# A change to a kernel

A Trainium2 kernel in raw Bass. Each change is traced through the code before it is run; then its result is given, and at the end why.

## The inputs

From the reference program:

~~~python
kernel_name = 'mk_flamingo_gated_d1_seqx_r4_1268f4'
~~~

The reference program's inputs, by name, type and shape:

~~~text
x: float32 [32, 112, 256]
ctx_1024: float32 [32, 375, 256]
g_xattn: float32 [1]
g_ffn: float32 [1]
L0_xattn_ln_m_g: float32 [256]
L0_xattn_ln_m_b: float32 [256]
L0_xattn_ln_l_g: float32 [256]
L0_xattn_ln_l_b: float32 [256]
L0_xattn_Wq: float32 [256, 1024]
L0_xattn_Wkv: float32 [256, 2048]
L0_xattn_Wout: float32 [1024, 256]
L0_ffn_gate_w: float32 [256, 8]
L0_ffn_w1: float32 [8, 256, 1024]
L0_ffn_b1: float32 [8, 1024]
L0_ffn_w2: float32 [8, 1024, 256]
L0_ffn_b2: float32 [8, 256]
~~~

## The kernel

This version passes the check below. Parts that the changes do not touch are left out, as marked.

~~~python
import concourse.bass as bass
from concourse import mybir
from contextlib import ExitStack
F32 = mybir.dt.float32
F32R = mybir.dt.float32r
F16 = mybir.dt.float16
I32 = mybir.dt.int32
U32 = mybir.dt.uint32
ALU = mybir.AluOpType
ACT = mybir.ActivationFunctionType
AX = mybir.AxisListType
NB, LQ, LC, D = 32, 112, 375, 256
H, DH = 16, 64
LK = LC + LQ
LKP = LK + LK % 2
KD = D // 128
CT, CP = 3, LC // 3
NP = H // 2
KT = 4
INNER = H * DH
E, TOPK, F = 8, 2, 1024
EPS = 1e-5
ROWS = 256
TILES = (NB * LQ * TOPK + E * (ROWS - 1)) // ROWS
X_SCALE = 1024.0
P_SHIFT = 14 * 0.6931471805599453
V_SCALE = 2.0 ** -23
PS = 4
# ... lines 29 to 35 stand in the diff
def is_batch(b):
    return 0 <= b < NB
def units_of(t):
    b, j = span(t)
# ... lines 40 to 49 stand in the diff
def attention(nc, x, ctx_in, g_x, ln_m_g, ln_m_b, ln_l_g, ln_l_b, wq, wkv, wout, gate_w, x2_out, xn_out, top_v, top_i, ident, w1, w2, peaks):
    with ExitStack() as st:
        sb = lambda name, shape, dt=F32: st.enter_context(nc.sbuf_tensor(name, shape, dt))
        sem = lambda name: st.enter_context(nc.semaphore(name))
        bank = lambda name: st.enter_context(nc.psum_tensor(name, [128, 512], F32))
        wkv_hi = sb("wkv_hi", [128, KD, 2 * INNER], F16)
        wkv_lo = sb("wkv_lo", [128, KD, 2 * INNER], F16)
        wq_hi = sb("wq_hi", [128, KD, INNER], F16)
        wq_lo = sb("wq_lo", [128, KD, INNER], F16)
        wout_hi = sb("wout_hi", [128, NP, D], F16)
        wout_lo = sb("wout_lo", [128, NP, D], F16)
        gate_sb = sb("gate_sb", [128, KD, E])
        affine = sb("affine", [128, 4, KD])
# ... lines 63 to 69 left out
        scale_i = sb("att_scale_i", [128, 2, 4], I32)
        scale = scale_i[:, 0].bitcast(F32)
        inverse = scale_i[:, 1].bitcast(F32)
        undo = sb("att_undo", [128, 6])
        ctx_sb = sb("ctx_sb", [128, 2, CT, D])
        x_sb = sb("x_sb", [128, 2, D])
# ... lines 76 to 82 stand in the diff
        kv_hi = sb("kv_hi", [128, 2, KD, LKP], F16)
        kv_lo = sb("kv_lo", [128, 2, KD, LKP], F16)
        q_hi = sb("q_hi", [128, NP, LQ], F32R)
        q_lo = sb("q_lo", [128, NP, LQ], F32R)
        k_hi = sb("k_hi", [128, NP, LKP], F32R)
        k_lo = sb("k_lo", [128, NP, LKP], F32R)
        v_sb = sb("v_sb", [128, 2, KT, H, 2, DH], F16)
        p_f = sb("p_f", [128, 2, 2, 512])
        p_parts = sb("p_parts", [128, PS, 2, 2, 512], F16)
        pt_sb = sb("pt_sb", [128, PS, 16 * LQ + 16], F16)
        neg_max = sb("neg_max", [128, 2, 4])
        shift = sb("shift", [128, 2, 4])
        row_sum = sb("row_sum", [128, 4, 4])
        inv_sum = sb("inv_sum", [128, 4, 4])
        o_sum = sb("o_sum", [128, 2, 4, DH])
        o_f = sb("o_f", [128, 2, 4, DH])
        o_parts = sb("o_parts", [128, 2, 2, INNER], F16)
        ot_sb = sb("ot_sb", [128, 2, 16 * LQ + 16], F16)
        res_sb = sb("res_sb", [128, 2, D])
        x2_sb = sb("x2_sb", [128, 2, D])
        xn_sb = sb("xn_sb", [128, 2, D])
# ... lines 104 to 106 left out
        xnt_sb = sb("xnt_sb", [128, KD, LQ])
# ... lines 108 to 110 left out
        w_part = sb("w_part", [128, 2, 512])
        scores_ps = [bank(f"scores_ps{n}") for n in range(4)]
        proj_ps = [bank("proj_ps0"), bank("proj_ps1")]
        pv_ps = bank("pv_ps")
        tail_ps = bank("tail_ps")
        w_loaded = sem("w_loaded"); wq_loaded = sem("wq_loaded"); wout_loaded = sem("wout_loaded"); small_loaded = sem("small_loaded")
        part_loaded = sem("part_loaded"); peak_done = sem("peak_done"); set_up = sem("set_up"); tanh_done = sem("tanh_done")
        scale_step = sem("scale_step"); peaks_moved = sem("att_peaks_moved"); scales_ready = sem("att_scales_ready")
        w_high = sem("att_w_high"); w_ready = sem("w_ready"); v_cleared = sem("v_cleared")
        ctx_loaded = [sem("ctx_loaded0"), sem("ctx_loaded1")]
        res_loaded = [sem("res_loaded0"), sem("res_loaded1")]
        stats_done = sem("stats_done"); moments_done = sem("moments_done"); pool_step = sem("pool_step")
        norm_done = sem("norm_done")
        proj_done = sem("proj_done")
        kq_high = sem("kq_high"); kq_low = sem("kq_low"); v_high = sem("v_high"); v_low = sem("v_low")
        kv_affine = sem("kv_affine"); kvhi_done = sem("kvhi_done"); kvlo_done = sem("kvlo_done")
        scores_done = sem("scores_done"); max_done = sem("max_done"); bias_done = sem("bias_done"); exp_done = sem("exp_done")
        p_high = sem("p_high"); p_low = sem("p_low"); p_moved = [sem(f"p_moved{n}") for n in range(PS)]
        pv_done = sem("pv_done"); inv_done = sem("inv_done"); o_summed = sem("o_summed"); o_scaled = sem("o_scaled"); o_high = sem("o_high"); o_low = sem("o_low")
        o_moved = [sem("o_moved0"), sem("o_moved1")]
        out_done = sem("out_done"); x2_done = sem("x2_done"); stats2_done = sem("stats2_done"); rstd2_done = sem("rstd2_done")
        xn_done = sem("xn_done"); xnt_done = sem("xnt_done"); xnt_copied = sem("xnt_copied"); logits_done = sem("logits_done")
        logits_copied = sem("logits_copied"); top_done = sem("top_done"); stored = [sem("stored0"), sem("stored1")]
        block = st.enter_context(nc.Block())
        v_flat = v_sb[:, :, :, :, :, :].rearrange("p a b c e d -> p (a b c e d)").bitcast(F32)
        stage = v_flat[:, 0:KD * 2 * INNER].rearrange("p (k n) -> p k n", k=KD)
        stage_q = v_flat[:, KD * 2 * INNER:KD * 3 * INNER].rearrange("p (k n) -> p k n", k=KD)
        stage_out = v_flat[:, KD * 3 * INNER:KD * 3 * INNER + NP * D].rearrange("p (j n) -> p j n", j=NP)
        def unit_ready(kind, index):
            n = UNIT_NUMBER[kind, index]
            return n + 1, proj_ps[n % 2]
# ... lines 142 to 153 stand in the diff
                s = b % 2
                sp.dma_start(ctx_sb[0:CP, s], ctx_in[b].rearrange("(t p) d -> p t d", p=CP)).then_inc(ctx_loaded[s], 16)
                sp.dma_start(x_sb[0:LQ, s], x[b]).then_inc(ctx_loaded[s], 16)
            load(0)
            for k in range(KD):
                sp.dma_start(stage[:, k], wkv[k * 128:(k + 1) * 128]).then_inc(w_loaded, 16)
            for n, a in enumerate((ln_m_g, ln_m_b, ln_l_g, ln_l_b)):
                sp.dma_start(affine[:, n, :], a.rearrange("(k p) -> p k", p=128), allow_slow_non_contiguous=True).then_inc(small_loaded, 16)
            sp.dma_start(tanh_g[:, :], g_x.partition_broadcast(128)).then_inc(small_loaded, 16)
            sp.dma_start(gate_sb[:, :, :], gate_w.rearrange("(k p) e -> p k e", p=128)).then_inc(small_loaded, 16)
            sp.dma_start(stage_q, wq.rearrange("(k p) n -> p k n", p=128)).then_inc(wq_loaded, 16)
            sp.dma_start(stage_out, wout.rearrange("(j p) n -> p j n", p=128)).then_inc(wout_loaded, 16)
            load(1)
            for t in STEPS:
                b, j = span(t)
                for p in (t - 2, t - 1):
                    if t % 2 == 1 or not is_pair(p):
                        continue
                    s = p % PS
                    sp.wait_ge(p_low, 2 * p + 2)
                    if p >= PS:
                        sp.wait_ge(pv_done, p - PS + 1)
                    sp.dma_start_transpose(pt_sb[:, s, 0:16 * LQ].rearrange("p (n q) -> p n q", q=LQ),
                                           p_parts[0:LQ, s].rearrange("p h a n -> p (h a n)")).then_inc(p_moved[s], 16)
                ob = out_batch(t, NP + 5)
                if ob is not None:
                    s = ob % 2
                    sp.wait_ge(o_low, 4 * ob + 4)
                    if ob >= 2:
# ... lines 183 to 191 stand in the diff
                    for n, w in enumerate((w1, w2)):
                        rows = w.rearrange("e a b -> (e a) b")
                        each = rows.shape[0] // NB
# ... lines 195 to 205 stand in the diff
                    sp.dma_start(x2_out[ob], x2_sb[0:LQ, s]).then_inc(stored[s], 16)
                    sp.wait_ge(xn_done, ob + 1)
                    sp.dma_start(xn_out[ob], xn_sb[0:LQ, s]).then_inc(stored[s], 16)
            for s in stored:
                sp.wait_ge(s, NB // 2 * 32)
        @block.gpsimd
        def _(pool):
            pool.memset(ident[:, :], 0.0).then_inc(pool_step, 1)
            pool.memset(half[:, :], -0.5).then_inc(pool_step, 1)
            pool.wait_ge(pool_step, 2)
            pool.affine_select(out=ident[:, :], in_=ident[:, :], compare_op=ALU.not_equal, fill=1.0, base=0,
                               pattern=[[-1, 128]], channel_multiplier=1).then_inc(pool_step, 1)
            pool.memset(kv_f[:, :, LK:LKP], 0.0).then_inc(pool_step, 1)
            pool.memset(ones[:, :], 1.0).then_inc(pool_step, 1)
            pool.memset(moments[:, :, :], 1.0).then_inc(pool_step, 1)
            pool.memset(eps[:, :], EPS).then_inc(pool_step, 1)
            pool.wait_ge(pool_step, 7)
            pool.sem_inc(set_up, 1)
            for s in range(PS):
# ... lines 225 to 246 stand in the diff
                    pool.tensor_tensor(p_parts[0:LQ, p % PS, h, 1, 0:LK], p_f[0:LQ, p % 2, h, 0:LK], p_parts[0:LQ, p % PS, h, 0, 0:LK], ALU.subtract).then_inc(p_low, 1)
            def o_low_of(g):
                b, n = g // 4, g % 4
                pool.wait_ge(o_high, g + 1)
                pool.tensor_tensor(o_parts[0:LQ, b % 2, 1, 4 * DH * n:4 * DH * (n + 1)], o_f[0:LQ, g % 2].rearrange("p h d -> p (h d)"),
                                   o_parts[0:LQ, b % 2, 0, 4 * DH * n:4 * DH * (n + 1)], ALU.subtract).then_inc(o_low, 1)
            for t in STEPS:
                b, j = span(t)
                g = (t - LAG - 2) // 2
                if t % 2 == 0 and is_pair(t - 2):
                    p_low_of(t - 2)
                if t % 2 == 0 and 0 <= g < PAIRS // 2:
                    pool.wait_ge(o_summed, g + 1)
                    pool.wait_ge(inv_done, g + 1)
                    if g >= 2:
                        pool.wait_ge(o_high, g - 1)
# ... lines 263 to 300 stand in the diff
                    pool.wait_ge(rstd2_done, 2 * ob + 1)
                    pool.tensor_tensor(rstd2[0:LQ, 1:2], rstd2[0:LQ, 0:1], half[0:LQ, 0:1], ALU.pow).then_inc(rstd2_done, 1)
        @block.scalar
        def _(act):
            act.wait_ge(small_loaded, 16 * 6)
            act.activation(tanh_g[:, :], tanh_g[:, :], ACT.Tanh).then_inc(tanh_done, 1)
# ... lines 307 to 314 stand in the diff
                    if p >= 2:
                        act.wait_ge(p_low, 2 * (p - 2) + 2)
                n = 2 * (p % 2) + h
                act.activation(p_f[0:LQ, p % 2, h, 0:LK], scores_ps[n][0:LQ, 0:LK], ACT.Exp, bias=shift[0:LQ, p // 2 % 2, n:n + 1],
                               accum_out=row_sum[0:LQ, p // 2 % 4, n:n + 1]).then_inc(exp_done, 1)
            def p_high_of(p):
                if p >= PS:
                    act.wait_ge(p_moved[p % PS], 16 * (p // PS))
                for h in range(2):
                    act.wait_ge(exp_done, 2 * p + h + 1)
                    act.activation(p_parts[0:LQ, p % PS, h, 0, 0:LK], p_f[0:LQ, p % 2, h, 0:LK], ACT.Copy).then_inc(p_high, 1)
# ... lines 326 to 334 stand in the diff
                    act.activation(q_hi[:, 4 * n:4 * n + 4], ps[:, 0:4 * LQ].rearrange("p (m q) -> p m q", m=4), ACT.Copy,
# ... lines 336 to 362 stand in the diff
                    done, ps = unit_ready("V", t + NP)
                    act.wait_ge(proj_done, done)
                    c, half_ = j % KT, j // KT
                    rows = 128 if c < KT - 1 else LKP - 128 * (KT - 1)
                    if b in (-1, 0) and j == 0:
# ... lines 368 to 373 stand in the diff
                    p_high_of(t - 1)
        @block.vector
        def _(dve):
            dve.wait_ge(set_up, 1)
            n_step = [0]
# ... lines 379 to 382 left out
            def weight_scales():
                flat = lambda a: a.rearrange("p k n -> p (k n)")
                dve.wait_ge(small_loaded, 16 * 6)
                dve.tensor_reduce(peak[:, 3:4], affine[:, 0:4:2, :], AX.XY, ALU.max, apply_absolute_value=True)
                dve.tensor_reduce(peak[:, 4:5], affine[:, 1:4:2, :], AX.XY, ALU.max, apply_absolute_value=True)
                dve.wait_ge(w_loaded, 32)
                dve.tensor_reduce(peak[:, 0:1], flat(stage), AX.X, ALU.max, apply_absolute_value=True)
                dve.wait_ge(wq_loaded, 16)
                dve.tensor_reduce(peak[:, 1:2], flat(stage_q), AX.X, ALU.max, apply_absolute_value=True)
                dve.wait_ge(wout_loaded, 16)
                then(dve.tensor_reduce(peak[:, 2:3], flat(stage_out), AX.X, ALU.max, apply_absolute_value=True))
                dve.sem_inc(peaks_moved, 1)
                dve.wait_ge(peaks_moved, 2)
                then(dve.tensor_reduce(peak_t[:, :], tail_ps[0:5, 0:128], AX.X, ALU.max))
# ... lines 397 to 399 left out
                then(dve.tensor_copy(peak_e[:, :], tail_ps[:, 128:133]))
                then(dve.scalar_tensor_tensor(out=peak_e[:, 3:4], in0=peak_e[:, 3:4], scalar=16.0, in1=peak_e[:, 4:5], op0=ALU.mult, op1=ALU.add))
                then(dve.tensor_scalar(exponent[:, 0], peak_e[:, 0:4].bitcast(I32), 23, None, ALU.arith_shift_right))
                then(dve.tensor_scalar(exponent[:, 1], exponent[:, 0], -1.0, 268.0, ALU.mult, ALU.add))
                then(dve.tensor_scalar(exponent[:, 2], exponent[:, 1], 156.0, None, ALU.min))
                then(dve.tensor_scalar(exponent[:, 3], exponent[:, 2], -1.0, 254.0, ALU.mult, ALU.add))
                then(dve.tensor_scalar(scale_i[:, :, :], exponent[:, 2:4], float(2 ** 23), None, ALU.mult))
                dve.sem_inc(scales_ready, 1)
                then(dve.tensor_scalar(affine[:, :, :].rearrange("p a k -> p (a k)"), affine[:, :, :].rearrange("p a k -> p (a k)"), scale[:, 3:4], None, ALU.mult))
                then(dve.tensor_tensor(undo[:, 2:3], inverse[:, 3:4], inverse[:, 0:1], ALU.mult))
                then(dve.tensor_scalar(undo[:, 3:4], undo[:, 2:3], inverse[:, 2:3], 1.0 / V_SCALE, ALU.mult, ALU.mult))
                then(dve.tensor_scalar(undo[:, 4:5], undo[:, 2:3], inverse[:, 3:4], float(DH) ** -0.5, ALU.mult, ALU.mult))
                then(dve.tensor_scalar(undo[:, 0:1], undo[:, 4:5], inverse[:, 1:2], None, ALU.mult))
                dve.wait_ge(tanh_done, 1)
                then(dve.tensor_scalar(undo[:, 1:2], undo[:, 3:4], tanh_g[:, :], None, ALU.mult))
                dve.sem_inc(scales_ready, 1)
            def split_kv_weights():
# ... lines 417 to 431 stand in the diff
                dve.tensor_reduce(neg_max[0:LQ, p // 2 % 2, n:n + 1], scores_ps[n][0:LQ, 0:LK], AX.X, ALU.max, negate=True).then_inc(max_done, 1)
            def bias(p):
                n = 2 * (p % 2)
                dve.wait_ge(max_done, 2 * p + 2)
                dve.tensor_scalar(shift[0:LQ, p // 2 % 2, n:n + 2], neg_max[0:LQ, p // 2 % 2, n:n + 2], P_SHIFT, None, ALU.add).then_inc(bias_done, 1)
# ... lines 437 to 458 stand in the diff
                    dve.scalar_tensor_tensor(out=q_lo[:, 4 * n:4 * n + 4], in0=ps[:, 0:4 * LQ].rearrange("p (m q) -> p m q", m=4), scalar=undo[:, 0:1],
                                             in1=q_hi[:, 4 * n:4 * n + 4].bitcast(F32), op0=ALU.mult, op1=ALU.subtract).then_inc(kq_low, 1)
                if t % 2 == 0 and is_pair(t):
                    maximum(t, 0)
                    maximum(t, 1)
# ... lines 464 to 467 left out
                if is_pair(t + NP):
                    done, ps = unit_ready("K", t + NP)
                    dve.wait_ge(kq_high, kq_count("K", t + NP))
                    dve.tensor_tensor(k_lo[:, j], ps[:, 0:LKP], k_hi[:, j].bitcast(F32), ALU.subtract).then_inc(kq_low, 1)
                    done, ps = unit_ready("V", t + NP)
                    dve.wait_ge(v_high, t + NP + 1)
                    c, half_ = j % KT, j // KT
                    rows = 128 if c < KT - 1 else LKP - 128 * (KT - 1)
# ... lines 476 to 506 stand in the diff
                    dve.wait_ge(res_loaded[s], 16 * (ob // 2 + 1))
                    if ob >= 2:
                        dve.wait_ge(stored[s], 32 * (ob // 2))
                    dve.scalar_tensor_tensor(out=x2_sb[0:LQ, s], in0=tail_ps[0:LQ, 0:D], scalar=undo[0:LQ, 1:2], in1=res_sb[0:LQ, s],
                                             op0=ALU.mult, op1=ALU.add).then_inc(x2_done, 1)
                    dve.wait_ge(x2_done, ob + 1)
# ... lines 513 to 527 stand in the diff
                    dve.max_index(max_i[0:LQ, :], max_v[0:LQ, :], logits_sb[0:LQ, :]).then_inc(top_done, 1)
                    dve.wait_ge(top_done, 2 * ob + 2)
                    dve.tensor_copy(top_v[0:LQ, ob], max_v[0:LQ, 0:TOPK])
                    dve.tensor_copy(top_i[0:LQ, ob], max_i[0:LQ, 0:TOPK])
        @block.tensor
        def _(pe):
            pe.wait_ge(set_up, 1)
            pe.wait_ge(peaks_moved, 1)
            nc.tensor.transpose(tail_ps[0:5, 0:128], peak[:, :], ident[:, :]).then_inc(peaks_moved, 1)
            pe.wait_ge(peaks_moved, 3)
            nc.tensor.matmul(tail_ps[:, 128:133], ones[0:5, :], peak_diag[:, :], start=True, stop=True).then_inc(peaks_moved, 1)
            def take(kind, index):
                n = UNIT_NUMBER[kind, index]
                if n >= 2:
                    old, i = UNITS[n - 2]
                    if old in ("K", "Q"):
# ... lines 544 to 546 left out
                    else:
                        pe.wait_ge(kv_affine, i + 1)
                return proj_ps[n % 2]
            def three(out, lhs, rhs):
                n = 0
                for k in range(KD):
                    for a, c in ((0, 0), (0, 1), (1, 0)):
                        last = nc.tensor.matmul(out, lhs(a, k), rhs(c, k), start=(n == 0), stop=(n == 3 * KD - 1))
                        n += 1
                return last
            for t in STEPS:
                b, j = span(t)
                s1 = (b + 1) % 2
                if t % 2 == 0 and is_pair(t):
# ... lines 561 to 566 left out
                    for p in (t, t + 1):
                        for n, (qq, kk) in enumerate(((q_hi, k_hi), (q_hi, k_lo), (q_lo, k_hi))):
                            for h in range(2):
                                rows = slice(64 * h, 64 * h + 64)
                                last = nc.tensor.matmul(scores_ps[2 * (p % 2) + h][0:LQ, 0:LKP], qq[rows, p % NP], kk[rows, p % NP], start=(n == 0), stop=(n == 2))
                                if n == 2:
                                    last.then_inc(scores_done, 1)
                if is_pair(t + NP):
                    if j == 0:
                        pe.wait_ge(kvlo_done, 2 * (b + 1) + 2)
                        if b == -1:
                            pe.wait_ge(w_ready, 2)
                    ps = take("K", t + NP)
                    three(ps[:, 0:LKP], lambda a, k: (wkv_hi, wkv_lo)[a][:, k, j * 128:j * 128 + 128],
                          lambda c, k: (kv_hi, kv_lo)[c][:, s1, k]).then_inc(proj_done, 1)
                    c_, half_ = j % KT, j // KT
                    rows = 128 if c_ < KT - 1 else LKP - 128 * (KT - 1)
                    ps = take("V", t + NP)
                    three(ps[0:rows, :], lambda a, k: (kv_hi, kv_lo)[a][:, s1, k, c_ * 128:c_ * 128 + rows],
                          lambda c, k: (wkv_hi, wkv_lo)[c][:, k, INNER + half_ * 512:INNER + half_ * 512 + 512]).then_inc(proj_done, 1)
                p = t - LAG
                if is_pair(p):
                    pb, pj = span(p)
                    s, sv = p % PS, pb % 2
                    pe.wait_ge(p_moved[s], 16 * (p // PS + 1))
                    if pj == 0:
                        pe.wait_ge(v_low, NP * (pb + 1))
                    if p % 2 == 0 and p >= 2:
                        pe.wait_ge(o_summed, p // 2)
                    for h in range(2):
                        n = 2 * pj + h
                        at = 128 * (2 * (p % 2) + h)
                        block_of = lambda a, c: pt_sb[:, s, ((2 * h + a) * KT + c) * LQ:((2 * h + a) * KT + c) * LQ + 128]
                        for a, c in ((0, 0), (1, 0), (1, 1), (1, 2), (1, 3), (0, 1), (0, 2), (0, 3)):
                            if a == 0:
                                last = nc.tensor.matmul(pv_ps[:, at:at + 128], block_of(0, c), v_sb[:, sv, c, n].rearrange("p a d -> p (a d)"), start=(c == 0), stop=(c == KT - 1))
# ... lines 603 to 609 stand in the diff
                        pe.wait_ge(w_ready, 4)
                    pe.wait_ge(o_moved[s], 16 * (ob // 2 + 1))
                    if ob >= 1:
                        pe.wait_ge(logits_copied, ob)
                    for i in range(NP):
# ... lines 615 to 642 stand in the diff
                    for m in range(4):
                        i = 4 * n + m
                        last = three(ps[:, m * LQ:(m + 1) * LQ], lambda a, k: (wq_hi, wq_lo)[a][:, k, i * 128:i * 128 + 128],
                                     lambda c, k: (kv_hi, kv_lo)[c][:, s1, k, LC:LK])
                    last.then_inc(proj_done, 1)
def routed_ffn(nc, g_x, w1, b1, w2, b2, x2_in, xn_in, out, y_rows, top_v, top_i, peaks):
    NTOK = NB * TOPK
    with ExitStack() as st:
        sb = lambda name, shape, dt=F32: st.enter_context(nc.sbuf_tensor(name, shape, dt))
        sem = lambda name: st.enter_context(nc.semaphore(name))
        bank = lambda name: st.enter_context(nc.psum_tensor(name, [128, 512], F32))
        KF = F // 128
        w1_hi = sb("w1_hi", [128, KD, E, F], F16)
        w1_lo = sb("w1_lo", [128, KD, E, F], F16)
        w2_hi = sb("w2_hi", [128, KF, E, D], F16)
        w2_lo = sb("w2_lo", [128, KF, E, D], F16)
        space = sb("space", [128, NB + 4, D])
        N_HALF = 2 * TILES
# ... lines 661 to 663 left out
        x_sb = space[:, 0:4].rearrange("p (s a) d -> p s a d", s=2)
# ... lines 665 to 685 left out
        scale = scale_i[:, 0].bitcast(F32)
# ... lines 687 to 723 left out
        step = sem("step"); counted = sem("counted"); ratio_ready = sem("ratio_ready"); act_done = sem("act_done")
# ... lines 725 to 857 left out
        def _(act):
# ... lines 859 to 870 left out
            def body(t):
                if t.has(1):
                    e1 = expert(act, t, 1)
                    for m in range(4):
# ... lines 875 to 877 left out
                        for c in range(2):
                            last = act.activation(g_sb[:, m % 2, c], h_ps[m][:, c * ROWS:c * ROWS + ROWS], ACT.Gelu,
# ... lines 880 to 883 left out
        def _(dve):
# ... lines 885 to 897 left out
            L = slice(0, LQ)
# ... lines 899 to 927 left out
            for e in range(E):
                last = dve.tensor_scalar(onehot[L, e], top_f[L, :, :], float(e), None, ALU.is_equal)
# ... lines 930 to 942 left out
            for e in range(E):
                last = dve.tensor_tensor_scan(slot[L, e], ones[L, 0:NB], total[L, e], slot_start[L, e:e + 1], ALU.mult, ALU.add)
# ... lines 945 to 948 left out
            for k in range(TOPK):
                last = dve.tensor_tensor(picked[L, k], slot[L, :, :], onehot[L, :, k], ALU.mult)
            then(last)
            for k in range(TOPK):
                last = dve.tensor_reduce(slot_f[L, k], picked[L, k].rearrange("p e b -> p b e"), AX.X, ALU.add)
# ... lines 954 to 1003 left out
            def body(t):
# ... lines 1005 to 1007 left out
                if t.has(2):
                    s = t.at % 2
                    dve.wait_ge(xt_done, t(1, 3))
                    rows = xt_ps[:, :].rearrange("p (k t) -> p k t", k=KD)
# ... lines 1012 to 1037 left out
        def _(pe):
# ... lines 1039 to 1045 left out
            rows = member[0:LQ, :, :].rearrange("p e b -> p (e b)")
            nc.tensor.matmul(small_ps[0:LQ, 0:E * NB], before_me[0:LQ, 0:LQ], rows, start=True, stop=True)
            nc.tensor.matmul(small_ps[0:LQ, E * NB:2 * E * NB], ones[0:LQ, 0:LQ], rows, start=True, stop=True).then_inc(counted, 1)
            for k in range(TOPK):
                for h in range(2):
# ... lines 1051 to 1053 left out
                    for b in range(NB // 2):
                        last = nc.tensor.matmul(small_ps[:, n * N_HALF:(n + 1) * N_HALF], low_hot[0:LQ, k, h * NB // 2 + b], high_hot[0:LQ, k, h * NB // 2 + b],
# ... lines 1056 to 1061 left out
            def body(t):
                if t.has(1):
# ... lines 1064 to 1066 left out
                    for m in range(4):
                        if t.at >= 0:
                            pe.wait_ge(gelu_done, t(4, m + 1))
                        for c in range(2):
                            f = (m * 2 + c) * 128
                            for k in range(KD):
                                for n, (a, b) in enumerate(PARTS):
                                    last = nc.tensor.matmul(h_ps[m][:, c * ROWS:c * ROWS + ROWS], (w1_hi, w1_lo)[a][:, k, bass.ds(e1, 1), f:f + 128].rearrange("p o f -> p (o f)"),
                                                            (xt_hi, xt_lo)[b][:, s1, k], start=(k == n == 0), stop=(k == KD - 1 and n == 2))
                        last.then_inc(h_done, 1)
                if t.has(2):
# ... lines 1078 to 1080 left out
                    for k in range(KD):
                        for a in range(2):
                            last = nc.tensor.transpose(xt_ps[:, k * ROWS + a * 128:k * ROWS + a * 128 + 128], x_sb[:, t.at % 2, a, k * 128:k * 128 + 128], ident2[:, :])
# ... lines 1084 to 1108 left out
        peaks = st.enter_context(nc.sbuf_tensor("peaks", [128, NB, 2], F32))
# ... lines 1110 to 1116 left out
def kernel(**inputs):
# ... lines 1118 to 1123 left out
    for name in _INS:
        a = _np.ascontiguousarray(inputs[name])
        arrays[f"in_{name}_dram"] = a
        args.append(nc.dram_tensor(f"in_{name}_dram", a.shape, _mybir.dt.from_np(a.dtype), kind="ExternalInput").ap())
    for i, (shape, dtype) in enumerate(_OUTS):
        dt = _mybir.dt.from_np(_np.dtype(dtype))
        args.append(nc.dram_tensor(f"out_{i}_dram", shape, dt, kind="ExternalOutput").ap())
# ... lines 1131 to 1134 left out
~~~

## The check

Each version is built for the chip and then run in the instruction-level simulator with its race detector on. The run must end, and the outputs must be finite and agree with the reference within bounds. A version can fail by a data race, a semaphore race, a deadlock, NaN or inf, wrong values, a read of memory that it has not written, or a refusal by the build. The simulator fills memory that was never written with NaN and refuses most reads of bytes that still belong to an earlier tile. The race detector takes semaphore waits and drains, with what follows from them, as order. Queue order serves between TensorE's matmuls and transposes, except in the row-tile case below; on another engine it does not order a compute instruction's write after an earlier compute instruction's read, whatever the distance. It also counts as data races, when nothing orders them, two engines on one PSUM bank and 32-partition quadrant, reads included; two matmuls from different row tiles of one tiling mode into one bank and quadrant; and two Pool instructions in which different Q7 cores both read or both write the same 16 partitions, the cores being counted from each operand's start partition. A wait on an engine's compute instruction covers its earlier compute instructions. Most reads of SBUF or PSUM bytes last written under another tensor's name are refused, padding included.

## Change 1, to the kernel above

~~~diff
--- before.py
+++ after.py
@@ -29,7 +29,7 @@
 LAG = 4
 def span(t):
     return t // NP, t % NP
-STEPS = range(-2 * NP, NB * NP + 2 * NP + 5)
+STEPS = range(-3 * NP, NB * NP + 3 * NP)
 PAIRS = NB * NP
 def is_pair(p):
     return 0 <= p < PAIRS
@@ -40,10 +40,10 @@
     found = []
     if is_pair(t + NP):
         found += [("K", t + NP), ("V", t + NP)]
-    if j in (4, 6) and is_batch(b + 2):
-        found.append(("T", 2 * (b + 2) + (j - 4) // 2))
-    if j in (5, 7) and is_batch(b + 1):
-        found.append(("Q", 2 * (b + 1) + (j - 5) // 2))
+    if j in (2, 4) and is_batch(b + 2):
+        found.append(("T", 2 * (b + 2) + (j - 2) // 2))
+    if j in (3, 7) and is_batch(b + 1):
+        found.append(("Q", 2 * (b + 1) + (j - 3) // 4))
     return found
 UNITS = [u for t in STEPS for u in units_of(t)]
 UNIT_NUMBER = {u: n for n, u in enumerate(UNITS)}
@@ -76,7 +76,7 @@
         norm_sb = sb("norm_sb", [128, CT + 1, D])
         stats = sb("stats", [128, CT + 1, 6])
         moments = sb("moments", [128, CT + 1, 2])
-        rstd = sb("rstd", [128, 4 * (CT + 1)])
+        rstd = sb("rstd", [128, 2, CT + 1])
         half = sb("half", [128, CT + 1])
         eps = sb("eps", [128, CT + 1])
         kv_f = sb("kv_f", [128, KD, LKP])
@@ -142,12 +142,15 @@
         def kq_count(kind, index):
             if kind == "K":
                 b, j = span(index)
-                return 10 * b + j + 1 + (1 if j >= 6 else 0)
+                return 10 * b + j + 1 + (1 if j >= 4 else 0)
             b, h = index // 2, index % 2
-            return 10 * b + (7 if h == 0 else 10)
+            return 10 * b + (5 if h == 0 else 10)
         def out_batch(t, step):
             b, j = span(t - step)
             return b if j == 0 and is_batch(b) else None
+        POOL_BASE, POOL_COUNT = 7 + PS + 2, 4
+        def subtracted(b):
+            return POOL_BASE + POOL_COUNT * (b + 1)
         @block.sync
         def _(sp):
             def load(b):
@@ -183,9 +186,14 @@
                         sp.wait_ge(out_done, ob - 1)
                     sp.dma_start_transpose(ot_sb[:, s, 0:16 * LQ].rearrange("p (n q) -> p n q", q=LQ),
                                            o_parts[0:LQ, s].rearrange("p a n -> p (a n)")).then_inc(o_moved[s], 16)
-                if j == 5 and b + 4 >= 2 and is_batch(b + 4):
-                    sp.wait_ge(norm_done, b + 3)
-                    load(b + 4)
+                if j == 7 and b + 5 >= 2 and is_batch(b + 5):
+                    sp.wait_ge(pool_step, subtracted(b + 3))
+                    load(b + 5)
+                if j == 7 and is_batch(b):
+                    s = b % 2
+                    if b >= 2:
+                        sp.wait_ge(x2_done, b - 1)
+                    sp.dma_start(res_sb[0:LQ, s], x[b]).then_inc(res_loaded[s], 16)
                 if j == 1 and is_batch(b):
                     if b >= 1:
                         sp.wait_ge(peak_done, b)
@@ -195,11 +203,7 @@
                         part = rows[b * each:(b + 1) * each]
                         part = part.rearrange("r (a n) -> (r a) n", n=512) if n == 0 else part.rearrange("(r a) n -> r (a n)", a=2)
                         sp.dma_start(w_part[:, n], part).then_inc(part_loaded, 16)
-                    s = b % 2
-                    if b >= 2:
-                        sp.wait_ge(x2_done, b - 1)
-                    sp.dma_start(res_sb[0:LQ, s], x[b]).then_inc(res_loaded[s], 16)
-                ob = out_batch(t, 2 * NP + 2)
+                ob = out_batch(t, 3 * NP + 1)
                 if ob is not None:
                     s = ob % 2
                     sp.wait_ge(x2_done, ob + 1)
@@ -225,22 +229,8 @@
                 pool.memset(p_parts[0:LQ, s, :, :, LK:512], 0.0).then_inc(pool_step, 1)
             pool.memset(pt_sb[:, :, 16 * LQ:], 0.0).then_inc(pool_step, 1)
             pool.memset(ot_sb[:, :, 16 * LQ:], 0.0).then_inc(pool_step, 1)
-            BASE = 7 + PS + 2
-            pool.wait_ge(pool_step, BASE)
+            pool.wait_ge(pool_step, POOL_BASE)
             pool.sem_inc(set_up, 1)
-            N = CT + 1
-            r = lambda a, k=None: rstd[0:CP, a * N:(a + 1) * N] if k is None else rstd[0:LQ, a * N + CT:a * N + CT + 1]
-            COUNT = 8
-            def normalise(b, op, done):
-                s = b % 2
-                rows_c = ctx_sb[0:CP, s] if op == ALU.subtract else norm_sb[0:CP, 0:CT]
-                rows_l = x_sb[0:LQ, s] if op == ALU.subtract else norm_sb[0:LQ, CT]
-                if op == ALU.subtract:
-                    col_c, col_l = moments[0:CP, 0:CT, 0:1], moments[0:LQ, CT, 0:1]
-                else:
-                    col_c, col_l = rstd[0:CP, CT + 1:2 * CT + 1][:, :, None], rstd[0:LQ, 2 * CT + 1:2 * CT + 2]
-                pool.tensor_tensor(norm_sb[0:CP, 0:CT], rows_c, col_c.broadcast_to((CP, CT, D)), op)
-                pool.tensor_tensor(norm_sb[0:LQ, CT], rows_l, col_l.broadcast_to((LQ, D)), op).then_inc(done, 1)
             def p_low_of(p):
                 for h in range(2):
                     pool.wait_ge(p_high, 2 * p + h + 1)
@@ -263,38 +253,44 @@
                     pool.tensor_tensor(o_f[0:LQ, g % 2], o_sum[0:LQ, g % 2], inv_sum[0:LQ, g % 4, :, None].broadcast_to((LQ, 4, DH)), ALU.mult).then_inc(o_scaled, 1)
                 if t % 2 == 0 and is_pair(t - 1):
                     p_low_of(t - 1)
+                nb = b + 2
+                if j in (4, 6) and is_batch(nb):
+                    k = (j - 4) // 2
+                    pool.wait_ge(kvhi_done, 2 * nb + k + 1)
+                    pool.tensor_tensor(kv_lo[:, nb % 2, k], kv_f[:, k], kv_hi[:, nb % 2, k], ALU.subtract).then_inc(kvlo_done, 1)
                 if t % 2 == 0 and 0 <= g < PAIRS // 2:
                     o_low_of(g)
-                nb = b + 2
                 if j == 1 and is_batch(nb):
-                    step = lambda n: BASE + COUNT * nb + n
+                    pool.wait_ge(pool_step, subtracted(nb))
+                    pool.tensor_tensor(norm_sb[0:CP, 0:CT], norm_sb[0:CP, 0:CT], rstd[0:CP, 1, 0:CT, None].broadcast_to((CP, CT, D)), ALU.mult)
+                    pool.tensor_tensor(norm_sb[0:LQ, CT], norm_sb[0:LQ, CT], rstd[0:LQ, 1, CT:CT + 1].broadcast_to((LQ, D)), ALU.mult).then_inc(norm_done, 1)
+                nb = b + 3
+                if j == 3 and is_batch(nb):
+                    first = POOL_BASE + POOL_COUNT * nb
                     pool.wait_ge(moments_done, nb + 1)
-                    pool.tensor_tensor(r(0), moments[0:CP, :, 1], eps[0:CP, :], ALU.add).then_inc(pool_step, 1)
-                    pool.wait_ge(pool_step, step(1))
-                    pool.tensor_tensor(r(1), r(0), half[0:CP, :], ALU.pow).then_inc(pool_step, 1)
-                    pool.wait_ge(pool_step, step(2))
-                    pool.tensor_tensor(r(2, 1), r(1, 1), r(1, 1), ALU.mult).then_inc(pool_step, 1)
-                    pool.wait_ge(pool_step, step(3))
-                    pool.tensor_tensor(r(3, 1), r(2, 1), moments[0:LQ, CT:CT + 1, 1], ALU.mult).then_inc(pool_step, 1)
-                    pool.wait_ge(pool_step, step(4))
-                    pool.tensor_tensor(r(2, 1), r(3, 1), eps[0:LQ, 0:1], ALU.add).then_inc(pool_step, 1)
-                    pool.wait_ge(pool_step, step(5))
-                    pool.tensor_tensor(r(3, 1), r(2, 1), half[0:LQ, 0:1], ALU.pow).then_inc(pool_step, 1)
-                    pool.wait_ge(pool_step, step(6))
-                    pool.tensor_tensor(r(1, 1), r(1, 1), r(3, 1), ALU.mult).then_inc(pool_step, 1)
-                if j == 3 and is_batch(nb):
-                    pool.wait_ge(pool_step, BASE + COUNT * nb + 7)
+                    pool.tensor_scalar(rstd[0:CP, 0, 0:CT], moments[0:CP, 0:CT, 1], EPS, None, ALU.add).then_inc(pool_step, 1)
+                    pool.tensor_scalar(rstd[0:CP, 0, CT:CT + 1], moments[0:CP, CT:CT + 1, 1], 1.0 + EPS, EPS * EPS, ALU.mult, ALU.add).then_inc(pool_step, 1)
+                    pool.wait_ge(pool_step, first + 2)
+                    pool.tensor_tensor(rstd[0:CP, 1], rstd[0:CP, 0], half[0:CP, :], ALU.pow).then_inc(pool_step, 1)
+                if j == 5 and is_batch(nb):
+                    s = nb % 2
+                    pool.wait_ge(pool_step, POOL_BASE + POOL_COUNT * nb + 3)
                     if nb >= 1:
                         pool.wait_ge(kv_affine, 2 * nb)
-                    normalise(nb, ALU.subtract, pool_step)
-                if j == 3 and is_batch(nb):
-                    pool.wait_ge(pool_step, BASE + COUNT * nb + 8)
-                    normalise(nb, ALU.mult, norm_done)
-                if j in (5, 7) and is_batch(nb):
-                    k = (j - 5) // 2
-                    pool.wait_ge(kvhi_done, 2 * nb + k + 1)
-                    pool.tensor_tensor(kv_lo[:, nb % 2, k], kv_f[:, k], kv_hi[:, nb % 2, k], ALU.subtract).then_inc(kvlo_done, 1)
-                ob = out_batch(t, 2 * NP)
+                    pool.tensor_tensor(norm_sb[0:CP, 0:CT], ctx_sb[0:CP, s], moments[0:CP, 0:CT, 0:1].broadcast_to((CP, CT, D)), ALU.subtract)
+                    pool.tensor_tensor(norm_sb[0:LQ, CT], x_sb[0:LQ, s], moments[0:LQ, CT, 0:1].broadcast_to((LQ, D)), ALU.subtract).then_inc(pool_step, 1)
+                if t == -NP - 1:
+                    pool.wait_ge(w_ready, 2)
+                    pool.wait_ge(kvlo_done, 2)
+                    pool.memset(v_sb[96:128, 0, KT - 1], 0.0).then_inc(v_cleared, 1)
+                    pool.wait_ge(v_cleared, 1)
+                if t == -1:
+                    pool.wait_ge(w_ready, 4)
+                    pool.wait_ge(kvlo_done, 4)
+                    pool.wait_ge(pool_step, subtracted(2))
+                    pool.memset(v_sb[96:128, 1, KT - 1], 0.0).then_inc(v_cleared, 1)
+                    pool.wait_ge(v_cleared, 2)
+                ob = out_batch(t, NP + 15)
                 if ob is not None:
                     pool.wait_ge(stats2_done, 2 * ob + 2)
                     pool.tensor_tensor(rstd2[0:LQ, 0:1], moments2[0:LQ, 1:2], eps[0:LQ, 0:1], ALU.add).then_inc(rstd2_done, 1)
@@ -307,8 +303,6 @@
             act.wait_ge(scales_ready, 1)
             for k in range(KD):
                 act.activation(wkv_hi[:, k], stage[:, k], ACT.Copy, scale=scale[:, 0:1]).then_inc(w_high, 1)
-            act.activation(wq_hi[:, :, :], stage_q, ACT.Copy, scale=scale[:, 1:2]).then_inc(w_high, 1)
-            act.activation(wout_hi[:, :, :], stage_out, ACT.Copy, scale=scale[:, 2:3]).then_inc(w_high, 1)
             def exponential(p, h):
                 if h == 0:
                     act.wait_ge(bias_done, p + 1)
@@ -326,9 +320,12 @@
             for t in STEPS:
                 b, j = span(t)
                 qb = b if j == 0 else b + 1
+                if t == -NP - 2:
+                    act.activation(wq_hi[:, :, :], stage_q, ACT.Copy, scale=scale[:, 1:2]).then_inc(w_high, 1)
+                    act.activation(wout_hi[:, :, :], stage_out, ACT.Copy, scale=scale[:, 2:3]).then_inc(w_high, 1)
                 if t == 0:
                     act.wait_ge(set_up, 2)
-                if j in (0, 6) and is_batch(qb):
+                if j in (0, 4) and is_batch(qb):
                     n = 1 if j == 0 else 0
                     done, ps = unit_ready("Q", 2 * qb + n)
                     act.wait_ge(proj_done, done)
@@ -336,27 +333,20 @@
                                    scale=undo[:, 0:1]).then_inc(kq_high, 1)
                 if t % 2 == 0 and is_pair(t - 1):
                     p_high_of(t - 1)
-                g = (t - LAG - 2) // 2
-                if t % 2 == 0 and 0 <= g < PAIRS // 2:
-                    ob, n = g // 4, g % 4
-                    act.wait_ge(o_scaled, g + 1)
-                    if n == 0 and ob >= 2:
-                        act.wait_ge(o_moved[ob % 2], 16 * (ob // 2))
-                    act.activation(o_parts[0:LQ, ob % 2, 0, 4 * DH * n:4 * DH * (n + 1)], o_f[0:LQ, g % 2].rearrange("p h d -> p (h d)"), ACT.Copy).then_inc(o_high, 1)
+                ob = out_batch(t, 3 * NP + 2)
+                if ob is not None:
+                    act.wait_ge(xnt_done, ob + 1)
+                    act.activation(xnt_sb[:, :, :], tail_ps[:, 0:KD * LQ].rearrange("p (k q) -> p k q", k=KD), ACT.Copy).then_inc(xnt_copied, 1)
                 if t % 2 == 1 and is_pair(t):
                     exponential(t, 0)
                 if is_pair(t + NP):
                     done, ps = unit_ready("K", t + NP)
                     act.wait_ge(proj_done, done)
                     act.activation(k_hi[:, j], ps[:, 0:LKP], ACT.Copy).then_inc(kq_high, 1)
-                if j in (5, 7) and is_batch(b + 2):
-                    k = (j - 5) // 2
+                if j in (3, 5) and is_batch(b + 2):
+                    k = (j - 3) // 2
                     act.wait_ge(kv_affine, 2 * (b + 2) + k + 1)
                     act.activation(kv_hi[:, b % 2, k], kv_f[:, k], ACT.Copy).then_inc(kvhi_done, 1)
-                ob = out_batch(t, 2 * NP + 3)
-                if ob is not None:
-                    act.wait_ge(xnt_done, ob + 1)
-                    act.activation(xnt_sb[:, :, :], tail_ps[:, 0:KD * LQ].rearrange("p (k q) -> p k q", k=KD), ACT.Copy).then_inc(xnt_copied, 1)
                 if is_pair(t):
                     exponential(t, t % 2)
                 if is_pair(t + NP):
@@ -368,6 +358,13 @@
                         act.wait_ge(v_cleared, b + 2)
                     act.activation(v_sb[0:rows, (b + 1) % 2, c, 8 * half_:8 * half_ + 8, 0], ps[0:rows, :].rearrange("p (n d) -> p n d", d=DH),
                                    ACT.Copy, scale=V_SCALE).then_inc(v_high, 1)
+                g = (t - LAG - 2) // 2
+                if t % 2 == 0 and 0 <= g < PAIRS // 2:
+                    ob, n = g // 4, g % 4
+                    act.wait_ge(o_scaled, g + 1)
+                    if n == 0 and ob >= 2:
+                        act.wait_ge(o_moved[ob % 2], 16 * (ob // 2))
+                    act.activation(o_parts[0:LQ, ob % 2, 0, 4 * DH * n:4 * DH * (n + 1)], o_f[0:LQ, g % 2].rearrange("p h d -> p (h d)"), ACT.Copy).then_inc(o_high, 1)
                 if t % 2 == 0 and is_pair(t):
                     exponential(t, 1)
                 if t % 2 == 1 and is_pair(t - 1):
@@ -417,15 +414,12 @@
                 for k in range(KD):
                     dve.wait_ge(w_high, k + 1)
                     dve.scalar_tensor_tensor(out=wkv_lo[:, k], in0=stage[:, k], scalar=scale[:, 0:1], in1=wkv_hi[:, k], op0=ALU.mult, op1=ALU.subtract).then_inc(w_ready, 1)
-                dve.wait_ge(w_ready, 2)
-                dve.memset(v_sb[96:128, 0, KT - 1], 0.0).then_inc(v_cleared, 1)
-            def split_other_weights():
+            def split_q_weights():
                 dve.wait_ge(w_high, 3)
                 dve.scalar_tensor_tensor(out=wq_lo[:, :, :], in0=stage_q, scalar=scale[:, 1:2], in1=wq_hi[:, :, :], op0=ALU.mult, op1=ALU.subtract).then_inc(w_ready, 1)
+            def split_out_weights():
                 dve.wait_ge(w_high, 4)
                 dve.scalar_tensor_tensor(out=wout_lo[:, :, :], in0=stage_out, scalar=scale[:, 2:3], in1=wout_hi[:, :, :], op0=ALU.mult, op1=ALU.subtract).then_inc(w_ready, 1)
-                dve.wait_ge(w_ready, 4)
-                dve.memset(v_sb[96:128, 1, KT - 1], 0.0).then_inc(v_cleared, 1)
             def maximum(p, h):
                 n = 2 * (p % 2) + h
                 dve.wait_ge(scores_done, 2 * p + h + 1)
@@ -437,22 +431,16 @@
             for t in STEPS:
                 b, j = span(t)
                 nb = b + 2
-                if t == -2 * NP + 1:
+                if t == -3 * NP + 2:
                     weight_scales()
-                if t == -2 * NP + 2:
+                if t == -NP - 3:
                     split_kv_weights()
-                if t == -2 * NP + 7:
-                    split_other_weights()
-                if j in (5, 7) and is_batch(nb):
-                    k = (j - 5) // 2
-                    done, ps = unit_ready("T", 2 * nb + k)
-                    dve.wait_ge(proj_done, done)
-                    if nb >= 1:
-                        dve.wait_ge(kvlo_done, 2 * nb + k - 1)
-                    dve.tensor_scalar(kv_f[:, k, 0:LC], ps[:, 0:LC], affine[:, 0, k:k + 1], affine[:, 1, k:k + 1], ALU.mult, ALU.add)
-                    dve.tensor_scalar(kv_f[:, k, LC:LK], ps[:, LC:LK], affine[:, 2, k:k + 1], affine[:, 3, k:k + 1], ALU.mult, ALU.add).then_inc(kv_affine, 1)
+                if t == -NP + 2:
+                    split_q_weights()
+                if t == -2:
+                    split_out_weights()
                 qb = b if j == 0 else b + 1
-                if j in (0, 6) and is_batch(qb):
+                if j in (0, 4) and is_batch(qb):
                     n = 1 if j == 0 else 0
                     done, ps = unit_ready("Q", 2 * qb + n)
                     dve.wait_ge(kq_high, kq_count("Q", 2 * qb + n))
@@ -476,31 +464,22 @@
                     v_of = lambda a: v_sb[0:rows, (b + 1) % 2, c, 8 * half_:8 * half_ + 8, a]
                     dve.scalar_tensor_tensor(out=v_of(1), in0=ps[0:rows, :].rearrange("p (n d) -> p n d", d=DH), scalar=V_SCALE, in1=v_of(0),
                                              op0=ALU.mult, op1=ALU.subtract).then_inc(v_low, 1)
+                if j in (2, 4) and is_batch(nb):
+                    k = (j - 2) // 2
+                    done, ps = unit_ready("T", 2 * nb + k)
+                    dve.wait_ge(proj_done, done)
+                    if nb >= 1:
+                        dve.wait_ge(kvlo_done, 2 * nb + k - 1)
+                    dve.tensor_scalar(kv_f[:, k, 0:LC], ps[:, 0:LC], affine[:, 0, k:k + 1], affine[:, 1, k:k + 1], ALU.mult, ALU.add)
+                    dve.tensor_scalar(kv_f[:, k, LC:LK], ps[:, LC:LK], affine[:, 2, k:k + 1], affine[:, 3, k:k + 1], ALU.mult, ALU.add).then_inc(kv_affine, 1)
+                nb = b + 3
                 if j == 0 and is_batch(nb):
                     s = nb % 2
                     dve.wait_ge(ctx_loaded[s], 32 * (nb // 2 + 1))
-                    if nb >= 1:
-                        dve.wait_ge(norm_done, nb)
                     for n in range(CT + 1):
                         rows = ctx_sb[0:CP, s, n] if n < CT else x_sb[0:LQ, s]
                         dve.bn_stats(stats[0:rows.shape[0], n], rows).then_inc(stats_done, 1)
-                g = (t - LAG - 1) // 2
-                if t % 2 == 1 and 0 <= g < PAIRS // 2:
-                    dve.reciprocal(inv_sum[0:LQ, g % 4], row_sum[0:LQ, g % 4]).then_inc(inv_done, 1)
-                    dve.wait_ge(pv_done, 2 * g + 2)
-                    if g >= 2:
-                        dve.wait_ge(o_scaled, g - 1)
-                    dve.tensor_reduce(o_sum[0:LQ, g % 2], pv_ps[0:LQ, :].rearrange("p (h a d) -> p h d a", h=4, a=2), AX.X, ALU.add).then_inc(o_summed, 1)
-                if j == 1 and is_batch(nb):
-                    dve.wait_ge(stats_done, (CT + 1) * (nb + 1))
-                    for n in range(CT + 1):
-                        rows = CP if n < CT else LQ
-                        last = dve.bn_aggr(moments[0:rows, n], stats[0:rows, n])
-                    last.then_inc(moments_done, 1)
-                if j == 3 and is_batch(b):
-                    dve.wait_ge(part_loaded, 32 * (b + 1))
-                    dve.tensor_reduce(peaks[:, b], w_part[:, :, :], AX.X, ALU.max, apply_absolute_value=True).then_inc(peak_done, 1)
-                ob = out_batch(t, NP + 7)
+                ob = out_batch(t, NP + 14)
                 if ob is not None:
                     s = ob % 2
                     dve.wait_ge(out_done, ob + 1)
@@ -513,15 +492,36 @@
                     dve.bn_stats(stats2[0:LQ, :], x2_sb[0:LQ, s]).then_inc(stats2_done, 1)
                     dve.wait_ge(stats2_done, 2 * ob + 1)
                     dve.bn_aggr(moments2[0:LQ, :], stats2[0:LQ, :]).then_inc(stats2_done, 1)
-                ob = out_batch(t, 2 * NP + 1)
+                ob = out_batch(t, 3 * NP)
                 if ob is not None:
                     s = ob % 2
                     dve.wait_ge(rstd2_done, 2 * ob + 2)
                     dve.tensor_scalar(xn_sb[0:LQ, s], x2_sb[0:LQ, s], moments2[0:LQ, 0:1], rstd2[0:LQ, 1:2], ALU.subtract, ALU.mult).then_inc(xn_done, 1)
-                ob = out_batch(t, 2 * NP + 4)
+                g = (t - LAG - 1) // 2
+                if t % 2 == 1 and 0 <= g < PAIRS // 2:
+                    dve.wait_ge(exp_done, 4 * g + 4)
+                    dve.reciprocal(inv_sum[0:LQ, g % 4], row_sum[0:LQ, g % 4]).then_inc(inv_done, 1)
+                    dve.wait_ge(pv_done, 2 * g + 2)
+                    if g >= 2:
+                        dve.wait_ge(o_scaled, g - 1)
+                    dve.tensor_reduce(o_sum[0:LQ, g % 2], pv_ps[0:LQ, :].rearrange("p (h a d) -> p h d a", h=4, a=2), AX.X, ALU.add).then_inc(o_summed, 1)
+                if j == 1 and is_batch(nb):
+                    dve.wait_ge(stats_done, (CT + 1) * (nb + 1))
+                    if nb >= 1:
+                        dve.wait_ge(pool_step, subtracted(nb - 1))
+                    for n in range(CT + 1):
+                        rows = CP if n < CT else LQ
+                        last = dve.bn_aggr(moments[0:rows, n], stats[0:rows, n])
+                    last.then_inc(moments_done, 1)
+                if j == 5 and is_batch(b):
+                    dve.wait_ge(part_loaded, 32 * (b + 1))
+                    dve.tensor_reduce(peaks[:, b], w_part[:, :, :], AX.X, ALU.max, apply_absolute_value=True).then_inc(peak_done, 1)
+                ob = out_batch(t, 3 * NP + 3)
                 if ob is not None:
                     dve.wait_ge(logits_done, ob + 1)
                     dve.tensor_copy(logits_sb[0:LQ, :], tail_ps[0:LQ, 256:256 + E]).then_inc(logits_copied, 1)
+                ob = out_batch(t, 3 * NP + 6)
+                if ob is not None:
                     dve.wait_ge(logits_copied, ob + 1)
                     dve.max(max_v[0:LQ, :], logits_sb[0:LQ, :]).then_inc(top_done, 1)
                     dve.wait_ge(top_done, 2 * ob + 1)
@@ -603,7 +603,7 @@
                             else:
                                 last = nc.tensor.matmul(pv_ps[:, at:at + DH], block_of(1, c), v_sb[:, sv, c, n, 0], start=False, stop=False)
                     last.then_inc(pv_done, 1)
-                ob = out_batch(t, NP + 6)
+                ob = out_batch(t, NP + 13)
                 if ob is not None:
                     s = ob % 2
                     if ob == 0:
@@ -615,28 +615,28 @@
                         for n, (a, ww) in enumerate(((0, wout_hi), (0, wout_lo), (1, wout_hi))):
                             last = nc.tensor.matmul(tail_ps[:, 0:D], ot_sb[:, s, (NP * a + i) * LQ:(NP * a + i) * LQ + 128], ww[:, i], start=(i == n == 0), stop=(i == NP - 1 and n == 2))
                     last.then_inc(out_done, 1)
-                ob = out_batch(t, 2 * NP + 2)
+                ob = out_batch(t, 3 * NP + 1)
                 if ob is not None:
                     pe.wait_ge(xn_done, ob + 1)
                     for k in range(KD):
                         last = nc.tensor.transpose(tail_ps[:, k * LQ:(k + 1) * LQ], xn_sb[0:LQ, ob % 2, k * 128:(k + 1) * 128], ident[0:LQ, 0:LQ])
                     last.then_inc(xnt_done, 1)
-                ob = out_batch(t, 2 * NP + 3)
+                ob = out_batch(t, 3 * NP + 2)
                 if ob is not None:
                     pe.wait_ge(xnt_copied, ob + 1)
                     for k in range(KD):
                         last = nc.tensor.matmul(tail_ps[0:LQ, 256:256 + E], xnt_sb[:, k], gate_sb[:, k], start=(k == 0), stop=(k == KD - 1))
                     last.then_inc(logits_done, 1)
-                if j in (4, 6) and is_batch(b + 2):
-                    k = (j - 4) // 2
+                if j in (2, 4) and is_batch(b + 2):
+                    k = (j - 2) // 2
                     if k == 0:
                         pe.wait_ge(norm_done, b + 3)
                     ps = take("T", 2 * (b + 2) + k)
                     for n in range(CT):
                         nc.tensor.transpose(ps[:, n * CP:(n + 1) * CP], norm_sb[0:CP, n, k * 128:(k + 1) * 128], ident[0:CP, 0:CP])
                     nc.tensor.transpose(ps[:, LC:LK], norm_sb[0:LQ, CT, k * 128:(k + 1) * 128], ident[0:LQ, 0:LQ]).then_inc(proj_done, 1)
-                if j in (5, 7) and is_batch(b + 1):
-                    n = (j - 5) // 2
+                if j in (3, 7) and is_batch(b + 1):
+                    n = (j - 3) // 4
                     if b == -1 and n == 0:
                         pe.wait_ge(w_ready, 3)
                     ps = take("Q", 2 * (b + 1) + n)
~~~

### Trace

1. Hunks in diff order.
- STEPS becomes range(-24, 280). T units move to j=2,4 and Q units to j=3,7 (proj_ps banks, UNIT_NUMBER).
- rstd becomes [128,2,4], which is smaller.
- kq_count constants change. POOL_BASE=13, POOL_COUNT=4 and subtracted(b) are added.
- SP: load(b+5) at j=7 behind pool_step; res load at j=7; stores at 3NP+1.
- Pool: 3-step rstd, early subtract, later multiply, kv_lo moved earlier, the v_sb memsets (v_cleared) taken over, rstd2 at NP+15.
- ACT: wq_hi/wout_hi at t=-10; Q at j=0,4; xnt copy at 3NP+2; kv_hi at j=3,5; o_high moved later.
- DVE: weight work at t=-22, -11, -6, -2; T moved; bn_stats for b+3 without the norm_done wait; tail steps moved; an exp_done wait added.
- PE: out at NP+13, transposes at 3NP+1, logits at 3NP+2, T and Q moved.

2. Do the pool_step numbers fit? Setup gives 7+4+2=13. Batch nb adds two tensor_scalars, one pow, and one increment on the second subtract, so 4. `first + 2`, `+3` and `subtracted(nb)` = 13+4(nb+1) match, and only Pool increments, in order. Batch 0: 15, 16, 17. Batch 31: 141 at the end.

3. Is the new rstd formula right? Old last column: r1·r3 with r1=(v+e)^-½ and r3=(v/(v+e)+e)^-½, product (v+ev+e²)^-½. The new code takes `1.0 + EPS, EPS * EPS` through MULT, ADD, then pow: the same value. Rows 112..124 of the CT column are read, and `pool.memset(moments[:, :, :], 1.0)` wrote them.

4. Pow for batch nb (b=nb-3, j=3) writes rstd row 1, which multiply nb-1 read at j=1 of the same b. Is this Pool write ordered after the Pool read? The old norm_done wait on DVE is gone. `pool.wait_ge(pool_step, first + 2)` is met by tensor_scalars queued after that multiply, and such a wait covers earlier Pool instructions. The tensor_scalars overwrite row 0, read by the previous pow, which the `+ 3` wait at j=5 covered.

5. norm_sb: subtract nb at j=5 waits `kv_affine, 2 * nb`, both T evacuations of nb-1 (DVE j=2,4 of that b), hence after the PE transposes. Multiply waits subtracted(nb), and PE waits norm_done nb+1 at j=2. The moments rewrite waits subtracted(nb-1).

6. stats has lost its chain: bn_stats(nb) at j=0 against bn_aggr(nb-1) at j=1 of the step group before, both DVE.
- nb=1: t=-16 against -23. weight_scales at t=-22 lies between, and its `then` steps make DVE wait for increments on DVE compute instructions queued after bn_aggr.
- nb=2: t=-8 against -15. K0 is unit 2, so take waits T0's kv_affine, incremented by DVE at -14. ACT's K copy follows, and DVE waits kq_high for K0 above bn_stats in the same step.
- Middle batches have T units between as well, with the same take chain. Ordered.

7. ctx_sb/x_sb: load(b+5) shares a slot with b+3. subtracted(b+3) follows moments_done(b+3), so it covers bn_stats as well as the Pool reads. b=-3 loads batch 2, and the last load is batch 31. Counts 32*(nb//2+1) hold.

8. kq_count: ACT runs Q before K in a step. A batch yields K0..K3, Q0 (b=qb-1, j=4), K4..K7, Q1 (next j=0). Counts 1-4, 5, 6-9, 10 agree with `j >= 4`, `+5` and `+10`. DVE keeps the same order.

9. Does take still turn over? At j=3 Q0 replaces K3; at j=4 V4 waits Q0's kq_low, which ACT/DVE do first in step 4; V3 waits T0's kv_affine, done by DVE at the end of step 2. No circle. q_hi[0:4] rewritten at j=4 follows proj_done of Q0, issued after the scores of pairs 0..3 on PE. The waits in the omitted PE lines before scores are unseen; no changed line touches them.

10. kv_hi for b+2 at j=3 overwrites batch b, last read by Q1 of batch b at j=7 of the group before. ACT waited that unit's proj_done at j=0. kv_lo follows kvhi_done. Pool j=4,6 waits ACT j=3,5, which wait DVE j=2,4.

11. Staging in v_sb: 8192 fp32 words; slot 0 is words 0..4095 (stage), slot 1 is stage_q and stage_out. Can V overwrite live weights? V batch 0 starts at t=-8 behind v_cleared 1; the memset waits w_ready 2, which follows w_high and both stage reads. V batch 1 at t=0 waits v_cleared 2, after w_ready 4 (split_out at t=-2). Q0 at t=-5 waits w_ready 3, done by DVE at t=-6 from ACT at t=-10.

12. The memsets start at partition 96, so other Q7 cores than usual write those partitions. Is every earlier Pool write done? At t=-9, `kvlo_done, 2` waits the last Pool instruction (t=-10). At t=-1, `kvlo_done, 4` covers t=-2 and the subtract at t=-3. `pool.wait_ge(v_cleared, …)` blocks what follows. Closed in both directions.

13. o_f: scaling g overwrites what o_low(g-2) read, and rstd2's self-wait no longer stands near t=256. At g=127, t=260: o_low(126) waited o_high 127, which follows o_scaled 127, queued behind o_low(125). Ordered without rstd2.

14. ACT's later o_high: it waits o_scaled from Pool step t, after p_low(t-2). Pool's p_low(t-1) needs p_high(t-1), earlier in ACT's step; o_low then waits o_high. No cycle. Reciprocal's `exp_done, 4 * g + 4` equals pair 2g+1, h=1.

15. Tail for ob (offsets from 8ob): out 21, x2 22, rstd2 23, xn 24, transposes and stores 25, copy and logits 26, logits copy 27, top 30. Each waits its predecessor; the next out at 29 waits logits_copied ob+1, so tail_ps never has two engines at once. Last top: 278 < 280. Rewriting logits_sb follows top_done 2ob+2; max_v rewriting follows a DVE self-wait on the next logits_copied. moments2 and rstd2 rewrites follow that out_done chain.

16. res_sb at 8b+7 waits x2_done b-1; for b=2, t=23 against x2(0) at 22. w_part waits peak_done b, now set at j=5, before SP's next j=1. Stores wait xn_done of step 24, and SP's j=7 wait looks back to Pool j=5. SP does not lock.

17. Who raises set_up to 2 for ACT's t=0 wait is not in the printed lines; no changed line increments or drops it.

18. No fault was found. The riskiest new access is bn_stats over stats without norm_done, closed by the K chain through `pe.wait_ge(kv_affine, i + 1)`; next come the partition-96 memsets, closed by the kvlo_done waits. The forecast is a pass, the remaining doubt lying in omitted lines.

Verdict before the run: it passes the check (chance of passing: 86 in 100).

### Result

The version passed the check. It also gave the right result on a Trainium2 chip.

## Why change 1 passed

A near version failed with a data race:

~~~text
RaceCondition: Serialization hazard (Pool instruction with Q7 core 6 writing SBUF partitions 96-111 then Pool instruction with Q7 core 0 writing SBUF partitions 96-111): the earlier instruction is Pool instruction #32 and engine Pool is only synchronized with Pool instructions through #28 when the current instruction issues; two Q7 cores both reading, or both writing, the same 16 SBUF partitions at the same time can corrupt data and hang the Pool engine (seen on trn2 hardware). Make the Pool engine wait for the earlier instruction's completion before it issues the current one.
Earlier instruction:
[cut]
~~~

From that version to this one (the hunks that bear on the fault; 9 others are left out):

~~~diff
--- before.py
+++ after.py
@@ -281,8 +282,13 @@
                 if t == -NP - 1:
                     pool.wait_ge(w_ready, 2)
+                    pool.wait_ge(kvlo_done, 2)
                     pool.memset(v_sb[96:128, 0, KT - 1], 0.0).then_inc(v_cleared, 1)
+                    pool.wait_ge(v_cleared, 1)
                 if t == -1:
                     pool.wait_ge(w_ready, 4)
+                    pool.wait_ge(kvlo_done, 4)
+                    pool.wait_ge(pool_step, subtracted(2))
                     pool.memset(v_sb[96:128, 1, KT - 1], 0.0).then_inc(v_cleared, 1)
+                    pool.wait_ge(v_cleared, 2)
                 ob = out_batch(t, NP + 15)
                 if ob is not None:
~~~

The riskiest place is the `v_sb[96:128, ...]` clearing, moved from the Vector queue to Pool. Cores are counted from the operand's start partition, so core 0 writes partitions 96-111 here, while in an instruction starting at partition 0 core 6 writes them. The message states the rule: two cores writing the same 16 partitions need a completion wait between them. The GPSIMD page agrees that consecutive Pool instructions are no barrier.

The near version had only `pool.wait_ge(w_ready, 2)` before the first memset. `w_ready` is raised by Vector and says nothing of late Pool work. The message shows Pool synchronized through #28 with #32 outstanding. The message as printed is cut before it describes the two instructions. Likely it is batch 0's second `kv_lo` subtract at t=-10, then the memset at t=-9: from the pow at t=-13, awaited at t=-11, to that subtract is four instructions, matching 28 to 32.

This version adds `pool.wait_ge(kvlo_done, 2)`, which waits for that subtract and covers earlier Pool work. `pool.wait_ge(v_cleared, 1)` holds back the next instruction, so the reverse order is closed too. At t=-1, `kvlo_done, 4` and `v_cleared, 2` do the same; `subtracted(2)` is already covered there, its subtract standing at t=-3, ahead of the t=-2 one.

The trace in hindsight. The forecast was right. Step 12 decided it: it saw that a start at partition 96 changes the cores, and closed both directions with the `kvlo_done` and `v_cleared` waits. Step 17 is false: the diff prints the second increment, the unchanged `pool.sem_inc(set_up, 1)` right after `pool.wait_ge(pool_step, POOL_BASE)`, which follows the one after `pool.wait_ge(pool_step, 7)`. Step 13 is imprecise in one clause: `rstd2`'s wait still stands at t=255 (8·29+23), but ahead of o_low(125) at t=256, so its conclusion holds.

Recounted: 13+4·32=141 in step 2; K0 as unit 2 behind T0 in step 6; 4g+4 for pair 2g+1 in step 14; last top at 248+30=278 in step 15.

Step 6 for batch 1 leans on `then`, whose definition is left out, and step 9 leaves the waits before the scores unseen. The pass settles these for this version in the simulator. The separate run gave the right result on the chip.

To carry over. When a clear of a partition slice starting above 0 moves onto Pool, check for completion waits on Pool's own preceding instruction and before its next one, since cores are counted from the operand's start partition and a wait on another engine's work need not cover them.
